# A change to a kernel

A Trainium2 kernel in raw Bass. Each change is traced through the code before it is run; then its result is given, and at the end why.

## The inputs

From the reference program:

~~~python
kernel_name = 'mk_flamingo_gated_d2_seqx_r8_54fc59'
~~~

The reference program's inputs, by name, type and shape:

~~~text
x: float32 [8, 128, 256]
fside_S2_0: float32 [128]
ctx_2048: float32 [8, 128, 256]
mask_Bx1x2048_fk1: float32 [8, 1, 256]
g_xattn: float32 [2]
g_ffn: float32 [2]
L0_xattn_k: float32 [16, 256]
L0_ffn_kernel: float32 [256, 256]
L0_ffn_bias: float32 [256]
L1_xattn_Wq: float32 [128, 128]
L1_xattn_bq: float32 [128]
L1_xattn_Wk: float32 [128, 128]
L1_xattn_bk: float32 [128]
L1_xattn_Wv: float32 [128, 128]
L1_xattn_bv: float32 [128]
L1_ffn_gate_w: float32 [8, 256]
L1_ffn_w_gate: float32 [8, 256, 176]
L1_ffn_w_up: float32 [8, 256, 176]
L1_ffn_w_down: float32 [8, 176, 256]
L1_ffn_sw_gate: float32 [256, 704]
L1_ffn_sw_up: float32 [256, 704]
L1_ffn_sw_down: float32 [704, 256]
L1_ffn_shared_gate_w: float32 [256, 1]
~~~

## The kernel

This version passes the check below. Parts that the changes do not touch are left out, as marked.

~~~python
import concourse.bass as bass
from concourse import mybir
from contextlib import ExitStack
B, TOK, L = 8, 128, 256
NH0, HD0 = 16, 8
NH1, HD1 = 16, 8
NE, EI, SI = 8, 176, 704
NI = NE * EI + SI
NCH = -(-NI // 128)
WCOLS = 2 * 128 + 2 * 128 + L + 128
NEG = 1000000.0
QMAX = 127.0
ROUND = 12582912.0
EPS = 1e-05
NU = 2 * B
HU = NH1 // 2
def flamingo_program(nc, x, ctx, ctxT, mask, maskT, kpad, skip, gains, kern, biasq, wqkvT, bqk, bv,
                     routerT, wpack, ident_d, heads_d, earlier_d, out):
    f32, f32r, bf16 = mybir.dt.float32, mybir.dt.float32r, mybir.dt.bfloat16
    ALU, ACT, AX = mybir.AluOpType, mybir.ActivationFunctionType, mybir.AxisListType
    ds = bass.ds
    stack = ExitStack()
    with stack:
        def sb(name, shape, dt=f32):
            return stack.enter_context(nc.sbuf_tensor(name, shape, dt))
        def sem(name):
            return stack.enter_context(nc.semaphore(name))
        X = sb("X", [128, B, L])
        C = sb("C", [128, B, L])
        XN = sb("XN", [128, B, L])
        CT = sb("CT", [128, 2, B, TOK])
        VT = sb("VT", [128, 2, B, TOK])
        OT = sb("OT", [128, 2, B, TOK])
        CG = sb("CG", [128, B, L])
        T = sb("T", [128, 4, L])
        KVP = sb("KVP", [128, 4, 1024])
        ident = sb("ident", [128, 128])
# ... lines 38 to 57 left out
        MB = sb("MB", [128, B, L])
        msk = sb("msk", [B, L])
        HI = sb("HI", [128, B, L], f32r)
        LO = sb("LO", [128, B, L], f32r)
        VA = sb("VA", [128, 2 * B, NH1, 16])
        VR = sb("VR", [128, 2, 2, NH1, 16])
        QS = [sb(f"QS{j}", [128, HU, L], f32r) for j in range(4)]
        KS = [sb(f"KS{j}", [128, HU, L], f32r) for j in range(4)]
        negm = sb("negm", [128, 2, HU, 2])
        mT = sb("mT", [16, 2, 2, 128], f32r)
        osb = sb("osb", [128, 2, 4, L])
        rden = sb("rden", [128, 2, L])
        def row(t):
            return t.rearrange("p h l -> p (h l)")
# ... lines 72 to 75 left out
        nd = T[:, :, :].rearrange("p (r s) l -> p r s l", r=2)
        qb = T[:, :, :].rearrange("p j l -> p (j l)").bitcast(bf16).rearrange("p (b l) -> p b l", b=B)
        qbT = VR[:, :, :, :, :].rearrange("p r k h c -> p (r k h c)").bitcast(bf16).rearrange("p (k b t) -> p k b t", k=2, b=B)
        CR = VA[:, 0:B, :, :].rearrange("p b h c -> p (b h c)").rearrange("p (k b t) -> p k b t", k=2, b=B)
        KF = OT[:, :, :, :].rearrange("p k b t -> p (k b t)")
        VF = VT[:, :, :, :].rearrange("p k b t -> p (k b t)")
        QF = row(CG[:, :, :])
        AQ = row(QS[3][0:B, 0:6, :]).rearrange("p (r l) -> p r l", r=6)
        AK = row(KS[3][0:B, 0:6, :]).rearrange("p (r l) -> p r l", r=6)
        EXPS = [KVP[:, 2 * r:2 * r + 2, :].rearrange("p a n -> p (a n)") for r in range(2)]
        XT = VT
        XTH = row(HI[:, :, :]).rearrange("p (k t) -> p k t", k=2)
        XTL = row(LO[:, :, :]).rearrange("p (k t) -> p k t", k=2)
        WST = [KVP[:, r, 0:WCOLS] for r in range(2)]
        SIL = [KVP[:, 2, r * 512:(r + 1) * 512] for r in range(2)]
        TU = [KVP[:, 3, r * 512:(r + 1) * 512] for r in range(2)]
        HH = [osb[:, 0, 2 * r:2 * r + 2, :].rearrange("p a l -> p (a l)") for r in range(2)]
        WHI = [row(QS[r][:, :, :])[:, 0:WCOLS] for r in range(2)]
        WLO = [row(KS[r][:, :, :])[:, 0:768] for r in range(2)]
        HHI = [row(QS[2][:, :, :])[:, r * 512:(r + 1) * 512] for r in range(2)]
        HLO = [row(KS[2][:, :, :])[:, r * 512:(r + 1) * 512] for r in range(2)]
        CBT = row(QS[3][:, :, :])[:, 0:1024]
        ZR = row(KS[3][:, :, :])[:, 0:512]
# ... lines 99 to 101 left out
        LG = sb("LG", [128, B, NE + 1])
        EX = sb("EX", [128, B, NE])
        early = sb("early", [128, NE, NE])
        rank = sb("rank", [128, B, NE])
        CB = sb("CB", [128, B, NE + 1])
        PS = stack.enter_context(nc.psum_tensor("PS", [128, 8, 512], f32))
        def banks(a, n):
            return PS[:, a:a + n, :].rearrange("p a c -> p (a c)")
        def scratch(name, shape):
            return nc.dram_tensor(name, shape, f32, kind="Internal").ap()
        q_dram = scratch("q_dram", [2, 128, B * L])
        k_dram = scratch("k_dram", [2, 128, B * L])
        aq_dram = scratch("aq_dram", [B, 6, L])
        ak_dram = scratch("ak_dram", [B, 6, L])
        m_dram = scratch("m_dram", [NU, 2, 16, 128])
        o_dram = scratch("o_dram", [B, 2, 128, L])
        names = """x_in ctx_in ctxT_in consts_in kern_in attn_in mask_in router_in
            consts_done wq_done tanh_done var_done rstd_done xn_done vt_ps vt_done vc_done g_ps cg_done
            dstep astep pstep kt_ps diag_done sk_ps kq_done kv_done y_ps yx_done ot_part ot_ps x1_done
            kp_ps k_done k_hi k_lo k_out vp_ps v_t v_done va_ones aux_done aux_out zeroed mq_done
            xq_t xq_done qT_ps qT_done f_ps x2_done q_ps q_done q_hi q_lo q_out
            s_ps s_used mx_done mt_done m_out e_ps p_done pv_done o_sb o_out
            vr_done rden_done x3_done xt_ps xt_done xth_done xtl_done l_ps l_done l_exp cb_done
            cbt_ps cbt_done cbt_zero acc_zero zr_done whi_done wlo_done w_used
            guc_g guc_u guc_c sil_done t_done h_done hhi_done hlo_done down_done y_done out_done""".split()
        S = {n: sem(n) for n in names}
        T_in = [sem(f"T_in{j}") for j in range(4)]
        st_in = [sem(f"st_in{j}") for j in range(4)]
        m_in = [sem(f"m_in{j}") for j in range(4)]
        w_in = [sem(f"w_in{j}") for j in range(2)]
        nd_in = [sem(f"nd_in{j}") for j in range(2)]
        block = stack.enter_context(nc.Block())
        def need(eng, name, n):
            if not (isinstance(n, int) and n <= 0):
                eng.wait_ge(S[name], n)
        def after(eng, ins, name, n):
            ins.then_inc(S[name], 1)
            eng.wait_ge(S[name], n)
        class Steps:
            def __init__(self, eng, name):
                self.eng, self.name, self.n = eng, name, 0
            def tick(self, ins):
                ins.then_inc(S[self.name], 1)
                self.n += 1
            def sync(self):
                self.eng.wait_ge(S[self.name], self.n)
            def link(self, ins):
                self.tick(ins)
                self.sync()
        @block.sync
        def _(sp):
# ... lines 153 to 156 left out
            def load_T(i):
                for j in range(4):
                    need(sp, "y_ps", 4 * i + j - 3)
                    sp.dma_start(T[:, j, :], shifted[ds(4 * i + j, 1), :, :].rearrange("h p l -> (h p) l")).then_inc(T_in[j], 16)
            load_T(0)
            with sp.Fori(1, NH0 // 4) as i:
                load_T(i)
            sp.wait_ge(S["aux_done"], 13)
            sp.dma_start(aq_dram, AQ.bitcast(f32)).then_inc(S["aux_out"], 16)
            sp.dma_start(ak_dram, AK.bitcast(f32)).then_inc(S["aux_out"], 16)
            sp.wait_ge(S["k_hi"], 4)
            sp.dma_start(k_dram[0], row(HI[:, :, :]).bitcast(f32)).then_inc(S["k_out"], 16)
            sp.wait_ge(S["k_lo"], 4)
            sp.dma_start(k_dram[1], row(LO[:, :, :]).bitcast(f32)).then_inc(S["k_out"], 16)
            sp.wait_ge(S["q_hi"], 4)
            sp.dma_start(q_dram[0], row(HI[:, :, :]).bitcast(f32)).then_inc(S["q_out"], 16)
            sp.wait_ge(S["q_lo"], 4)
            sp.dma_start(q_dram[1], row(LO[:, :, :]).bitcast(f32)).then_inc(S["q_out"], 16)
            sp.wait_ge(S["k_out"], 32)
            sp.wait_ge(S["q_out"], 32)
            sp.wait_ge(S["aux_out"], 32)
            sp.wait_ge(S["zeroed"], 8)
            def halves(src, b, half):
                v = src.rearrange("s (d h) n -> (s d) h n", h=NH1)
                return v[:, half * HU:(half + 1) * HU, ds(b * L, L)]
            def load_stack(i, j):
                b, half = 2 * i + j // 2, j % 2
                need(sp, "e_ps", 8 * (4 * i + j - 3))
                q, k = halves(q_dram, b, half), halves(k_dram, b, half)
                sp.dma_start(QS[j][0:16, :, :].bitcast(f32), q).then_inc(st_in[j], 16)
                sp.dma_start(QS[j][16:24, :, :].bitcast(f32), q[8:16]).then_inc(st_in[j], 16)
                sp.dma_start(QS[j][24:32, :, :].bitcast(f32), q[0:8]).then_inc(st_in[j], 16)
                sp.dma_start(KS[j][0:16, :, :].bitcast(f32), k).then_inc(st_in[j], 16)
                sp.dma_start(KS[j][16:32, :, :].bitcast(f32), k).then_inc(st_in[j], 16)
                for dst, src in ((QS, aq_dram), (KS, ak_dram)):
                    rows = src[ds(b, 1), :, :].rearrange("b r t -> (b r) t").unsqueeze(1).to_broadcast([6, HU, L])
                    sp.dma_start(dst[j][32:38, :, :].bitcast(f32), rows).then_inc(st_in[j], 16)
            def move_max(i, j):
                u = 4 * i + j
                sp.wait_ge(S["mt_done"], 2 * u + 2)
                sp.dma_start(m_dram[ds(u, 1)].rearrange("u r s t -> (u r) s t"), mT[:, j % 2, :, :].bitcast(f32)).then_inc(S["m_out"], 16)
                sp.wait_ge(S["m_out"], 16 * u + 16)
                sp.dma_start(QS[j][36:38, :, :].bitcast(f32).rearrange("p h (c t) -> p (h c) t", c=2),
                             m_dram[ds(u, 1)].rearrange("u r s t -> (u s) r t")).then_inc(m_in[j], 16)
            def store_o(b, r):
                sp.wait_ge(S["o_sb"], 4 * b + 4)
                for g in range(4):
                    for s in range(2):
                        dst = o_dram[ds(b, 1), s].rearrange("b (a c d) t -> (b c) d a t", a=4, c=4)[g]
                        sp.dma_start(dst, osb[32 * g + 8 * s:32 * g + 8 * s + 8, r, :, :]).then_inc(S["o_out"], 16)
            def load_nd(b, r):
                sp.wait_ge(S["o_out"], 128 * b + 128)
                need(sp, "x3_done", 3 * (b - 1) + 1)
                sp.dma_start(nd[:, r, :, :], o_dram[ds(b, 1)].rearrange("b s c t -> (b c) s t")).then_inc(nd_in[r], 16)
            for j in range(4):
                load_stack(0, j)
            move_max(0, 0)
            move_max(0, 1)
            def sp_unit(i, j, first, last):
                b = 2 * i + j // 2
                if j % 2 == 0 and not (first and j == 0):
                    store_o(b - 1, (j // 2 + 1) % 2)
                if not last:
                    load_stack(i + 1, j)
                if not (last and j >= 2):
                    move_max(i + (j + 2) // 4, (j + 2) % 4)
                if j % 2 == 1 and not (first and j == 1):
                    load_nd(b - 1, (j // 2 + 1) % 2)
            for j in range(4):
# ... lines 226 to 232 left out
            load_nd(B - 1, 1)
            sp.wait_ge(S["x3_done"], 3 * B + 1)
            def load_w(i, r):
                need(sp, "whi_done", 2 * i + r - 1)
                need(sp, "wlo_done", 2 * i + r - 1)
                sp.dma_start(WST[r], wpack[ds(2 * i + r, 1), :, :].rearrange("c p n -> (c p) n")).then_inc(w_in[r], 16)
# ... lines 239 to 249 left out
        def _(act):
# ... lines 251 to 278 left out
            for n in range(4):
                act.wait_ge(S["q_done"], n + 1)
                act.activation(row(HI[:, :, :])[:, n * 512:(n + 1) * 512], QF[:, n * 512:(n + 1) * 512], ACT.Copy).then_inc(S["q_hi"], 1)
            def exps(i, j, q):
                u = 4 * i + j
                for g in range(4):
                    act.wait_ge(S["e_ps"], 8 * u + 4 * q + g + 1)
                    if g == 0:
                        need(act, "pv_done", 2 * u + q - 1)
                    act.activation(EXPS[q][:, 512 * g:512 * g + 512], PS[:, 4 + g % 2, :], ACT.Exp).then_inc(S["p_done"], 1)
            def evac_o(i, j, q):
                u, grp = 4 * i + j, 2 * (j % 2) + q
                act.wait_ge(S["pv_done"], 2 * u + q + 1)
                if grp == 0:
                    need(act, "o_out", 128 * (2 * i + j // 2 - 1))
                act.activation(osb[:, j // 2, grp, :], PS[:, 6 + q, 0:L], ACT.Copy).then_inc(S["o_sb"], 1)
            def act_unit(i, j, first):
                exps(i, j, 0)
                if not (first and j == 0):
                    evac_o(i + (j - 1) // 4, (j - 1) % 4, 1)
                exps(i, j, 1)
                evac_o(i, j, 0)
# ... lines 301 to 315 left out
            def split_w(i, r):
                c = 2 * i + r
                act.wait_ge(w_in[r], 16 * i + 16)
                need(act, "down_done", 2 * (c - 1))
                act.activation(WHI[r], WST[r], ACT.Copy).then_inc(S["whi_done"], 1)
            def act_group(i, m):
                n = 4 * i + m
                act.wait_ge(S["guc_g"], n + 1)
                need(act, "t_done", n - 1)
                act.activation(SIL[m % 2], PS[:, 4 + (3 * m) % 4, :], ACT.Silu).then_inc(S["sil_done"], 1)
            def act_hi(i, m):
                n = 4 * i + m
                act.wait_ge(S["h_done"], n + 1)
                need(act, "down_done", n - 1)
                act.activation(HHI[m % 2], HH[m % 2], ACT.Copy).then_inc(S["hhi_done"], 1)
            def act_chunks(i, first=False, last=False):
                for m in range(2 if last else 4):
                    if not (last and m == 1) and m % 2 == 1:
                        split_w(i + (m + 1) // 4, ((m + 1) // 2) % 2)
                    act_group(i, m)
                    act_hi(i, m)
# ... lines 337 to 342 left out
        def _(pool):
            ps = Steps(pool, "pstep")
            def power(k):
                pool.wait_ge(S["var_done"], k)
                pool.tensor_tensor(rstd[:, :], ve[:, :], mhalf[:, :], ALU.pow).then_inc(S["rstd_done"], 1)
# ... lines 348 to 355 left out
            def products(i):
                for j in range(4):
                    h = 4 * i + j
                    need(pool, "y_ps", h - 1)
                    v = vt16[:, :, ds(h * HD0, HD0)].unsqueeze(2).to_broadcast([128, 2 * B, HD0, HD0])
                    c = cr16[:, :, ds(h * HD0, HD0)].unsqueeze(3).to_broadcast([128, 2 * B, HD0, HD0])
                    o = KVP[:, j % 2, :].rearrange("p (n j i) -> p n j i", n=2 * B, j=HD0)
                    pool.tensor_tensor(o, v, c, ALU.mult).then_inc(S["kv_done"], 1)
# ... lines 364 to 368 left out
            def a(ins):
                aux[0] += 1
                after(pool, ins, "aux_done", aux[0])
# ... lines 372 to 380 left out
            a(pool.tensor_tensor(AK[:, 1, :], mtmp[:, 1, :], AK[:, 0, :].bitcast(f32), ALU.subtract))
            a(pool.tensor_tensor(AK[:, 3, :], mtmp[:, 1, :], AK[:, 0, :].bitcast(f32), ALU.subtract))
            a(pool.memset(AK[:, 4:6, :].bitcast(f32), 1.0))
            a(pool.memset(VA[:, :, :, 8:16], 1.0))
            power(2)
            for n in range(4):
                c = slice(n * 512, (n + 1) * 512)
                pool.wait_ge(S["k_hi"], n + 1)
                pool.tensor_tensor(row(LO[:, :, :])[:, c], KF[:, c], row(HI[:, :, :])[:, c].bitcast(f32), ALU.subtract).then_inc(S["k_lo"], 1)
            pool.wait_ge(S["v_t"], 4)
            for n in range(4):
                v = VF[:, n * 512:(n + 1) * 512].rearrange("p (n h d) -> p n h d", n=4, h=NH1)
                m = smt[:, 4 * n:4 * n + 4].unsqueeze(2).unsqueeze(3).to_broadcast([128, 4, NH1, HD1])
                pool.tensor_tensor(VA[:, 4 * n:4 * n + 4, :, 0:HD1], v, m, ALU.mult).then_inc(S["v_done"], 1)
            pool.wait_ge(S["aux_out"], 32)
            for t in QS + KS:
                pool.memset(row(t[:, :, :]).bitcast(f32), 0.0).then_inc(S["zeroed"], 1)
            power(3)
            pool.wait_ge(S["k_out"], 32)
            for n in range(4):
                c = slice(n * 512, (n + 1) * 512)
                pool.wait_ge(S["q_hi"], n + 1)
                pool.tensor_tensor(row(LO[:, :, :])[:, c], QF[:, c], row(HI[:, :, :])[:, c].bitcast(f32), ALU.subtract).then_inc(S["q_lo"], 1)
            pool.wait_ge(S["tanh_done"], 1)
            after(pool, pool.tensor_scalar(row(MB[:, :, :]), row(MB[:, :, :]), tg[:, 1:2], None, ALU.mult), "x3_done", 1)
            pool.wait_ge(S["v_done"], 4)
            def copy_v(b, r):
                need(pool, "pv_done", 4 * (b - 1))
                pool.tensor_copy(VR[:, r, :, :, :].rearrange("p k h c -> p (k h c)"),
                                 VA[:, ds(2 * b, 2), :, :].rearrange("p k h c -> p (k h c)")).then_inc(S["vr_done"], 1)
            def add_attention(b, r):
                pool.wait_ge(S["rden_done"], b + 1)
                n = nd[:, r, 0, :]
                after(pool, pool.tensor_tensor(n, n, rden[:, r, :], ALU.mult), "x3_done", 3 * b + 2)
                after(pool, pool.tensor_tensor(n, n, MB[:, ds(b, 1), :].rearrange("p b l -> p (b l)"), ALU.mult), "x3_done", 3 * b + 3)
                xb = X[:, ds(b, 1), :].rearrange("p b l -> p (b l)")
                pool.tensor_tensor(xb, xb, n, ALU.add).then_inc(S["x3_done"], 1)
            copy_v(0, 0)
            copy_v(1, 1)
            def pool_pair(i):
                for r in range(2):
                    copy_v(2 * i + r, r)
                    add_attention(2 * i + r - 2, r)
# ... lines 424 to 431 left out
            def split_low(i, r):
                c = 2 * i + r
                pool.wait_ge(S["whi_done"], c + 1)
                pool.tensor_tensor(WLO[r], WST[r][:, 0:768], WHI[r][:, 0:768].bitcast(f32), ALU.subtract).then_inc(S["wlo_done"], 1)
# ... lines 436 to 442 left out
        def _(dve):
            st = Steps(dve, "dstep")
            link, tick = st.link, st.tick
            def backwards(t):
                return t.rearrange("p b (k l) -> p b k l", k=2)[:, :, :, 127::-1]
            def layer_norm(k):
                for b in range(B):
                    tick(dve.bn_stats(bst[:, b, :], X[:, b, :]))
                st.sync()
                for b in range(B):
                    tick(dve.bn_aggr(mv[:, b, :], bst[:, b, :]))
                st.sync()
                dve.tensor_scalar(ve[:, :], mv[:, :, 1], EPS, None, ALU.add).then_inc(S["var_done"], 1)
                dve.wait_ge(S["rstd_done"], k)
                for b in range(B):
                    xb = X[:, b:b + 1, :]
                    xb, o = (backwards(xb), XN[:, b:b + 1, :].rearrange("p b (k l) -> p b k l", k=2)) if k == 1 else (xb, XN[:, b:b + 1, :])
                    dve.tensor_scalar(o, xb, mv[:, b, 0:1], rstd[:, b:b + 1],
                                      ALU.subtract, ALU.mult).then_inc(S["xn_done"], 1)
            def scale_of(amax, scale, inv, zero):
                link(dve.tensor_scalar(zero, amax, 0.0, None, ALU.is_equal))
                link(dve.scalar_tensor_tensor(out=scale, in0=amax, scalar=1.0 / QMAX, in1=zero, op0=ALU.mult, op1=ALU.add))
                if inv is not None:
                    link(dve.reciprocal(inv, scale))
# ... lines 467 to 499 left out
            def gate_rows(i):
                for j in range(4):
                    h, r = 4 * i + j, j % 2
                    dve.wait_ge(S["y_ps"], h + 1)
                    need(dve, "ot_part", h - 1)
                    c = ct16[:, :, ds(h * HD0, HD0)].unsqueeze(2).to_broadcast([128, 2 * B, HD0, HD0])
                    y = banks(2 * r, 2).rearrange("p (n j i) -> p n j i", n=2 * B, j=HD0)
                    yx = KVP[:, 2 + r, :].rearrange("p (n j i) -> p n j i", n=2 * B, j=HD0)
                    after(dve, dve.tensor_tensor(yx, y, c, ALU.mult), "yx_done", h + 1)
                    dve.tensor_reduce(ot16[:, :, ds(h * HD0, HD0)], yx, AX.X, ALU.add).then_inc(S["ot_part"], 1)
# ... lines 510 to 564 left out
            st.sync()
            dve.tensor_tensor(row(X[:, :, :]), row(X[:, :, :]), QF, ALU.add).then_inc(S["x2_done"], 1)
            dve.wait_ge(S["x2_done"], 1)
            layer_norm(3)
# ... lines 569 to 571 left out
                dve.wait_ge(S["q_ps"], n + 1)
                dve.scalar_tensor_tensor(out=QF[:, c], in0=PS[:, n, :], scalar=bqk_sb[:, 0:1], in1=row(MB[:, :, :])[:, c],
                                         op0=ALU.add, op1=ALU.mult).then_inc(S["q_done"], 1)
            def maxima(i, j):
                u = 4 * i + j
                for k in range(4):
                    dve.wait_ge(S["s_ps"], 5 * u + k + 1)
                    if k == 0:
                        need(dve, "s_ps", 5 * (u - 1))
                    half, hb = k // 2, 4 * (k % 2)
                    after(dve, dve.tensor_reduce(negm[:, j % 2, hb:hb + 4, half], banks(2 * ((5 * j + k) % 2), 2).rearrange("p (h s) -> p h s", h=4),
                                                 AX.X, ALU.max, negate=True), "s_used", 4 * u + k + 1)
            def split_max(i, j):
                u = 4 * i + j
                dve.wait_ge(S["s_ps"], 5 * u + 5)
                need(dve, "m_out", 16 * (u - 1))
                src = banks(2 * ((5 * j + 4) % 2), 1)[0:16, 0:128]
                after(dve, dve.tensor_copy(mT[:, j % 2, 0, :], src), "mt_done", 2 * u + 1)
                dve.tensor_tensor(mT[:, j % 2, 1, :], src, mT[:, j % 2, 0, :].bitcast(f32), ALU.subtract).then_inc(S["mt_done"], 1)
            def reciprocal_of(i, r):
                b = 2 * i + r
                dve.wait_ge(nd_in[r], 16 * i + 16)
                dve.reciprocal(rden[:, r, :], nd[:, r, 1, :]).then_inc(S["rden_done"], 1)
            dve.wait_ge(S["q_done"], 4)
            for j in range(2):
                maxima(0, j)
                split_max(0, j)
            def dve_unit(i, j, first, last):
                if not (last and j >= 2):
                    i2, j2 = i + (j + 2) // 4, (j + 2) % 4
                    maxima(i2, j2)
                    split_max(i2, j2)
                if j % 2 == 0 and not first:
                    reciprocal_of(i - 1, j // 2)
            for j in range(4):
                dve_unit(0, j, True, False)
            with dve.Fori(1, B // 2 - 1) as i:
                for j in range(4):
# ... lines 610 to 612 left out
            reciprocal_of(B // 2 - 1, 0)
            reciprocal_of(B // 2 - 1, 1)
            dve.wait_ge(S["x3_done"], 3 * B + 1)
            dve.wait_ge(S["q_out"], 32)
            layer_norm(4)
            xt = VF.rearrange("p (k t) -> p k t", k=2)
            for n in range(4):
                c = slice((n % 2) * 512, (n % 2 + 1) * 512)
                dve.wait_ge(S["xt_done"], n + 1)
                after(dve, dve.tensor_copy(XTH[:, n // 2, c], xt[:, n // 2, c]), "xth_done", n + 1)
                dve.tensor_tensor(XTL[:, n // 2, c], xt[:, n // 2, c], XTH[:, n // 2, c].bitcast(f32), ALU.subtract).then_inc(S["xtl_done"], 1)
            dve.wait_ge(S["l_ps"], 1)
            link(dve.tensor_copy(LG[:, :, :], PS[:, 4, 0:B * (NE + 1)].rearrange("p (b e) -> p b e", b=B)))
            lg = LG[:, :, 0:NE]
            after(dve, dve.tensor_reduce(small[:, 14, :], lg, AX.X, ALU.max), "l_done", 1)
            after(dve, dve.tensor_tensor(EX[:, :, :], lg, small[:, 14, :].unsqueeze(2).to_broadcast([128, B, NE]), ALU.subtract), "l_done", 2)
# ... lines 629 to 643 left out
            dve.tensor_tensor(CB[:, :, 0:NE], EX[:, :, :], small[:, 15, :].unsqueeze(2).to_broadcast([128, B, NE]), ALU.mult).then_inc(S["cb_done"], 1)
            dve.wait_ge(S["cbt_done"], 1)
            dve.tensor_tensor(CBT[32:32 + NE + 1, :], banks(5, 2)[0:NE + 1, :], CBT[0:NE + 1, :].bitcast(f32), ALU.subtract).then_inc(S["cbt_done"], 1)
            def gate_hidden(i, m):
                n = 4 * i + m
                dve.wait_ge(S["sil_done"], n + 1)
                dve.wait_ge(S["guc_u"], n + 1)
                after(dve, dve.tensor_tensor(TU[m % 2], SIL[m % 2], PS[:, 4 + (3 * m + 1) % 4, :], ALU.mult), "t_done", n + 1)
                dve.wait_ge(S["guc_c"], n + 1)
                need(dve, "hlo_done", n - 1)
                dve.tensor_tensor(HH[m % 2], TU[m % 2], PS[:, 4 + (3 * m + 2) % 4, :], ALU.mult).then_inc(S["h_done"], 1)
                dve.wait_ge(S["hhi_done"], n + 1)
                need(dve, "down_done", n - 1)
                dve.tensor_tensor(HLO[m % 2], HH[m % 2], HHI[m % 2].bitcast(f32), ALU.subtract).then_inc(S["hlo_done"], 1)
# ... lines 658 to 669 left out
        def _(pe):
# ... lines 671 to 693 left out
            def convolve(i):
                for j in range(4):
                    h, r = 4 * i + j, j % 2
                    pe.wait_ge(T_in[j], 16 * i + 16)
                    pe.wait_ge(S["kv_done"], h + 1)
                    need(pe, "yx_done", h - 1)
                    kv = KVP[:, r, :].rearrange("p (k n) -> p k n", k=2)
                    near, far = T[:, j, 0:128], T[:, j, 128:256]
                    mm(PS[:, 2 * r, :], near, kv[:, 0, :], start=True, stop=True)
                    mm(PS[:, 2 * r + 1, :], far, kv[:, 0, :], start=True, stop=False)
                    mm(PS[:, 2 * r + 1, :], near, kv[:, 1, :], start=False, stop=True).then_inc(S["y_ps"], 1)
# ... lines 705 to 741 left out
            for n in range(4):
                pe.wait_ge(S["xn_done"], 2 * B + 2 * n + 2)
                mm(PS[:, n, :], W3[:, 0, :], row(XN[:, :, :])[:, n * 512:(n + 1) * 512], start=True, stop=True).then_inc(S["q_ps"], 1)
            def max_tile(i, j, k):
                u = 4 * i + j
                if k == 0:
                    pe.wait_ge(st_in[j], 112 * i + 112)
                need(pe, *(("s_used", 4 * u), ("mt_done", 2 * u), ("s_used", 4 * u + 1), ("s_used", 4 * u + 2))[k])
                for n in range(4):
                    h, half = 4 * (k % 2) + n, k // 2
                    last = mm(banks(2 * ((5 * j + k) % 2), 2)[:, n * L:(n + 1) * L], QS[j][:, h, half * 128:(half + 1) * 128],
                              KS[j][:, h, :], start=True, stop=True)
                last.then_inc(S["s_ps"], 1)
            def turn_max(i, j):
                u = 4 * i + j
                pe.wait_ge(S["s_used"], 4 * u + 4)
                pe.transpose(banks(2 * ((5 * j + 4) % 2), 1)[0:16, 0:128], negm[:, j % 2, :, :].rearrange("p h c -> p (h c)"),
                             ident[:, :]).then_inc(S["s_ps"], 1)
            def scores(i, j, q):
                u = 4 * i + j
                if q == 0:
                    pe.wait_ge(m_in[j], 16 * i + 16)
                for g in range(4):
                    need(pe, "p_done", 8 * u + 4 * q + g - 1)
                    for k in range(2):
                        last = mm(PS[:, 4 + g % 2, k * L:(k + 1) * L], KS[j][:, 4 * q + g, k * 128:(k + 1) * 128],
                                  QS[j][:, 4 * q + g, :], start=True, stop=True)
                    last.then_inc(S["e_ps"], 1)
            def weigh(i, j, q):
                u = 4 * i + j
                if q == 0 and j % 2 == 0:
                    pe.wait_ge(S["vr_done"], 2 * i + j // 2 + 1)
                pe.wait_ge(S["p_done"], 8 * u + 4 * q + 4)
                need(pe, "o_sb", 2 * u + q - 1)
                for k in range(2):
                    for g in range(4):
                        h = 8 * (j % 2) + 4 * q + g
                        last = mm(PS[32 * g:32 * g + 16, 6 + q, 0:L], VR[:, (j // 2) % 2, k, h, :],
                                  EXPS[q][:, 512 * g + k * L:512 * g + (k + 1) * L], start=(k == 0), stop=(k == 1))
                last.then_inc(S["pv_done"], 1)
            def pe_unit(i, j, first, last):
                more = not (last and j >= 2)
                i2, j2 = i + (j + 2) // 4, (j + 2) % 4
                if more:
                    max_tile(i2, j2, 0)
                    max_tile(i2, j2, 1)
                scores(i, j, 0)
                if more:
                    max_tile(i2, j2, 2)
                if not (first and j == 0):
                    weigh(i + (j - 1) // 4, (j - 1) % 4, 1)
                if more:
                    max_tile(i2, j2, 3)
                scores(i, j, 1)
                weigh(i, j, 0)
                if more:
                    turn_max(i2, j2)
            pe.wait_ge(S["q_done"], 4)
            for j in range(2):
                for k in range(4):
                    max_tile(0, j, k)
                turn_max(0, j)
            for j in range(4):
                pe_unit(0, j, True, False)
            with pe.Fori(1, B // 2 - 1) as i:
# ... lines 807 to 811 left out
            for n in range(4):
                k = n // 2
                for b in range(4 * (n % 2), 4 * (n % 2) + 4):
                    pe.wait_ge(S["xn_done"], 3 * B + b + 1)
                    last = pe.transpose(PS[:, n, (b % 4) * 128:(b % 4 + 1) * 128], XN[:, b, k * 128:(k + 1) * 128], ident[:, :])
                last.then_inc(S["xt_ps"], 1)
            pe.wait_ge(S["xt_done"], 4)
            pe.wait_ge(S["router_in"], 32)
# ... lines 820 to 849 left out
            def down(i, m):
                n, r, t = 4 * i + m, m // 2, m % 2
                pe.wait_ge(S["hhi_done"], n + 1)
                pe.wait_ge(S["hlo_done"], n + 1)
                for b in range(4):
                    o = PS[:, 2 * t + b // 2, (b % 2) * L:(b % 2 + 1) * L]
                    c = slice(128 * b, 128 * b + 128)
                    mm(o, HHI[m % 2][:, c], WHI[r][:, 512:768], start=False, stop=False, skip_group_check=True)
                    mm(o, HHI[m % 2][:, c], WLO[r][:, 512:768], start=False, stop=False, skip_group_check=True)
                    last = mm(o, HLO[m % 2][:, c], WHI[r][:, 512:768], start=False, stop=False, skip_group_check=True)
                last.then_inc(S["down_done"], 1)
            def pe_chunks(i):
                for m in range(4):
                    gate_up(i + (m + 1) // 4, (m + 1) % 4)
                    down(i, m)
# ... lines 865 to 871 left out
def kernel(**inputs):
# ... lines 873 to 879 left out
    def hidden(experts, shared):
        w = np.concatenate([experts.transpose(1, 0, 2).reshape(L, NE * EI), shared, np.zeros((L, pad), f)], 1)
        return w.reshape(2, 128, NCH, 128).transpose(2, 1, 0, 3).reshape(NCH, 128, 256)
# ... lines 883 to 906 left out
    args = [nc.dram_tensor(n, v.shape, mybir.dt.from_np(v.dtype), kind="ExternalInput").ap() for n, v in arrays.items()]
    out = nc.dram_tensor("out", (B, TOK, L), mybir.dt.float32, kind="ExternalOutput").ap()
# ... lines 909 to 912 left out
~~~

## The check

Each version is built for the chip and then run in the instruction-level simulator with its race detector on. The run must end, and the outputs must be finite and agree with the reference within bounds. A version can fail by a data race, a semaphore race, a deadlock, NaN or inf, wrong values, a read of memory that it has not written, or a refusal by the build. The simulator fills memory that was never written with NaN and refuses most reads of bytes that still belong to an earlier tile. The race detector takes semaphore waits and drains, with what follows from them, as order. Queue order serves between TensorE's matmuls and transposes, except in the row-tile case below; on another engine it does not order a compute instruction's write after an earlier compute instruction's read, whatever the distance. It also counts as data races, when nothing orders them, two engines on one PSUM bank and 32-partition quadrant, reads included; two matmuls from different row tiles of one tiling mode into one bank and quadrant; and two Pool instructions in which different Q7 cores both read or both write the same 16 partitions, the cores being counted from each operand's start partition. A wait on an engine's compute instruction covers its earlier compute instructions. Most reads of SBUF or PSUM bytes last written under another tensor's name are refused, padding included.

## Change 1, to the kernel above

~~~diff
--- before.py
+++ after.py
@@ -109,19 +109,18 @@
             return PS[:, a:a + n, :].rearrange("p a c -> p (a c)")
         def scratch(name, shape):
             return nc.dram_tensor(name, shape, f32, kind="Internal").ap()
-        q_dram = scratch("q_dram", [2, 128, B * L])
-        k_dram = scratch("k_dram", [2, 128, B * L])
+        q_dram = scratch("q_dram", [B, 3, 128, L])
+        k_dram = scratch("k_dram", [B, 2, 128, L])
         aq_dram = scratch("aq_dram", [B, 6, L])
         ak_dram = scratch("ak_dram", [B, 6, L])
-        m_dram = scratch("m_dram", [NU, 2, 16, 128])
-        o_dram = scratch("o_dram", [B, 2, 128, L])
+        o_dram = scratch("o_dram", [B, 128, 2, L])
         names = """x_in ctx_in ctxT_in consts_in kern_in attn_in mask_in router_in
             consts_done wq_done tanh_done var_done rstd_done xn_done vt_ps vt_done vc_done g_ps cg_done
             dstep astep pstep kt_ps diag_done sk_ps kq_done kv_done y_ps yx_done ot_part ot_ps x1_done
             kp_ps k_done k_hi k_lo k_out vp_ps v_t v_done va_ones aux_done aux_out zeroed mq_done
             xq_t xq_done qT_ps qT_done f_ps x2_done q_ps q_done q_hi q_lo q_out
-            s_ps s_used mx_done mt_done m_out e_ps p_done pv_done o_sb o_out
-            vr_done rden_done x3_done xt_ps xt_done xth_done xtl_done l_ps l_done l_exp cb_done
+            s_ps s_used mx_done mt_done e_ps p_done pv_done o_sb o_out
+            vr_done turned rden_done x3_done xt_ps xt_done xth_done xtl_done l_ps l_done l_exp cb_done
             cbt_ps cbt_done cbt_zero acc_zero zr_done whi_done wlo_done w_used
             guc_g guc_u guc_c sil_done t_done h_done hhi_done hlo_done down_done y_done out_done""".split()
         S = {n: sem(n) for n in names}
@@ -137,6 +136,10 @@
         def after(eng, ins, name, n):
             ins.then_inc(S[name], 1)
             eng.wait_ge(S[name], n)
+        def tile_bank(j, k):
+            return 2 * ((5 * j + (k or -1)) % 2)
+        def turn_bank(j):
+            return 2 * ((j + 1) % 2)
         class Steps:
             def __init__(self, eng, name):
                 self.eng, self.name, self.n = eng, name, 0
@@ -164,62 +167,58 @@
             sp.wait_ge(S["aux_done"], 13)
             sp.dma_start(aq_dram, AQ.bitcast(f32)).then_inc(S["aux_out"], 16)
             sp.dma_start(ak_dram, AK.bitcast(f32)).then_inc(S["aux_out"], 16)
+            def store_part(dst, part, src):
+                return sp.dma_start(dst[:, part].rearrange("b p t -> p b t"), src[:, :, :].bitcast(f32))
             sp.wait_ge(S["k_hi"], 4)
-            sp.dma_start(k_dram[0], row(HI[:, :, :]).bitcast(f32)).then_inc(S["k_out"], 16)
+            store_part(k_dram, 0, HI).then_inc(S["k_out"], 16)
             sp.wait_ge(S["k_lo"], 4)
-            sp.dma_start(k_dram[1], row(LO[:, :, :]).bitcast(f32)).then_inc(S["k_out"], 16)
+            store_part(k_dram, 1, LO).then_inc(S["k_out"], 16)
             sp.wait_ge(S["q_hi"], 4)
-            sp.dma_start(q_dram[0], row(HI[:, :, :]).bitcast(f32)).then_inc(S["q_out"], 16)
+            store_part(q_dram, 0, HI).then_inc(S["q_out"], 16)
+            store_part(q_dram, 2, HI).then_inc(S["q_out"], 16)
             sp.wait_ge(S["q_lo"], 4)
-            sp.dma_start(q_dram[1], row(LO[:, :, :]).bitcast(f32)).then_inc(S["q_out"], 16)
+            store_part(q_dram, 1, LO).then_inc(S["q_out"], 16)
             sp.wait_ge(S["k_out"], 32)
-            sp.wait_ge(S["q_out"], 32)
+            sp.wait_ge(S["q_out"], 48)
             sp.wait_ge(S["aux_out"], 32)
             sp.wait_ge(S["zeroed"], 8)
-            def halves(src, b, half):
-                v = src.rearrange("s (d h) n -> (s d) h n", h=NH1)
-                return v[:, half * HU:(half + 1) * HU, ds(b * L, L)]
+            def stack_rows(src, parts, b, half, n):
+                v = bass.AP(src.tensor, half * HU * L, [[128 * L, parts * (B - 1) + n], [NH1 * L, 2 * HD1], [1, HU * L]])
+                return v[ds(parts * b, n), :, :]
             def load_stack(i, j):
                 b, half = 2 * i + j // 2, j % 2
                 need(sp, "e_ps", 8 * (4 * i + j - 3))
-                q, k = halves(q_dram, b, half), halves(k_dram, b, half)
-                sp.dma_start(QS[j][0:16, :, :].bitcast(f32), q).then_inc(st_in[j], 16)
-                sp.dma_start(QS[j][16:24, :, :].bitcast(f32), q[8:16]).then_inc(st_in[j], 16)
-                sp.dma_start(QS[j][24:32, :, :].bitcast(f32), q[0:8]).then_inc(st_in[j], 16)
-                sp.dma_start(KS[j][0:16, :, :].bitcast(f32), k).then_inc(st_in[j], 16)
-                sp.dma_start(KS[j][16:32, :, :].bitcast(f32), k).then_inc(st_in[j], 16)
+                sp.dma_start(QS[j][0:32, :, :].bitcast(f32), stack_rows(q_dram, 3, b, half, 2)).then_inc(st_in[j], 16)
+                for r in range(2):
+                    sp.dma_start(KS[j][16 * r:16 * r + 16, :, :].bitcast(f32), stack_rows(k_dram, 2, b, half, 1)).then_inc(st_in[j], 16)
                 for dst, src in ((QS, aq_dram), (KS, ak_dram)):
                     rows = src[ds(b, 1), :, :].rearrange("b r t -> (b r) t").unsqueeze(1).to_broadcast([6, HU, L])
                     sp.dma_start(dst[j][32:38, :, :].bitcast(f32), rows).then_inc(st_in[j], 16)
             def move_max(i, j):
-                u = 4 * i + j
-                sp.wait_ge(S["mt_done"], 2 * u + 2)
-                sp.dma_start(m_dram[ds(u, 1)].rearrange("u r s t -> (u r) s t"), mT[:, j % 2, :, :].bitcast(f32)).then_inc(S["m_out"], 16)
-                sp.wait_ge(S["m_out"], 16 * u + 16)
-                sp.dma_start(QS[j][36:38, :, :].bitcast(f32).rearrange("p h (c t) -> p (h c) t", c=2),
-                             m_dram[ds(u, 1)].rearrange("u r s t -> (u s) r t")).then_inc(m_in[j], 16)
+                sp.wait_ge(S["mt_done"], 2 * (4 * i + j) + 2)
+                for s in range(2):
+                    sp.dma_start(QS[j][36 + s:37 + s, :, :].bitcast(f32).rearrange("p h (c t) -> p (h c) t", c=2),
+                                 mT[:, j % 2, s, :].bitcast(f32)).then_inc(m_in[j], 16)
             def store_o(b, r):
                 sp.wait_ge(S["o_sb"], 4 * b + 4)
-                for g in range(4):
-                    for s in range(2):
-                        dst = o_dram[ds(b, 1), s].rearrange("b (a c d) t -> (b c) d a t", a=4, c=4)[g]
-                        sp.dma_start(dst, osb[32 * g + 8 * s:32 * g + 8 * s + 8, r, :, :]).then_inc(S["o_out"], 16)
+                for c in range(4):
+                    dst = o_dram[ds(b, 1)].rearrange("b (a c d) s t -> (b c) (d s) a t", a=4, c=4)[c]
+                    sp.dma_start(dst, osb[32 * c:32 * c + 16, r, :, :]).then_inc(S["o_out"], 16)
             def load_nd(b, r):
-                sp.wait_ge(S["o_out"], 128 * b + 128)
+                sp.wait_ge(S["o_out"], 64 * b + 64)
                 need(sp, "x3_done", 3 * (b - 1) + 1)
-                sp.dma_start(nd[:, r, :, :], o_dram[ds(b, 1)].rearrange("b s c t -> (b c) s t")).then_inc(nd_in[r], 16)
+                sp.dma_start(nd[:, r, :, :], o_dram[ds(b, 1)].rearrange("b c s t -> (b c) s t")).then_inc(nd_in[r], 16)
             for j in range(4):
                 load_stack(0, j)
             move_max(0, 0)
-            move_max(0, 1)
             def sp_unit(i, j, first, last):
                 b = 2 * i + j // 2
+                if not (last and j == 3):
+                    move_max(i + (j + 1) // 4, (j + 1) % 4)
                 if j % 2 == 0 and not (first and j == 0):
                     store_o(b - 1, (j // 2 + 1) % 2)
                 if not last:
                     load_stack(i + 1, j)
-                if not (last and j >= 2):
-                    move_max(i + (j + 2) // 4, (j + 2) % 4)
                 if j % 2 == 1 and not (first and j == 1):
                     load_nd(b - 1, (j // 2 + 1) % 2)
             for j in range(4):
@@ -290,7 +289,7 @@
                 u, grp = 4 * i + j, 2 * (j % 2) + q
                 act.wait_ge(S["pv_done"], 2 * u + q + 1)
                 if grp == 0:
-                    need(act, "o_out", 128 * (2 * i + j // 2 - 1))
+                    need(act, "o_out", 64 * (2 * i + j // 2 - 1))
                 act.activation(osb[:, j // 2, grp, :], PS[:, 6 + q, 0:L], ACT.Copy).then_inc(S["o_sb"], 1)
             def act_unit(i, j, first):
                 exps(i, j, 0)
@@ -381,7 +380,7 @@
             a(pool.tensor_tensor(AK[:, 1, :], mtmp[:, 1, :], AK[:, 0, :].bitcast(f32), ALU.subtract))
             a(pool.tensor_tensor(AK[:, 3, :], mtmp[:, 1, :], AK[:, 0, :].bitcast(f32), ALU.subtract))
             a(pool.memset(AK[:, 4:6, :].bitcast(f32), 1.0))
-            a(pool.memset(VA[:, :, :, 8:16], 1.0))
+            a(pool.memset(VA[:, :, :, :].rearrange("p n h (d s) -> p n h d s", s=2)[:, :, :, :, 1], 1.0))
             power(2)
             for n in range(4):
                 c = slice(n * 512, (n + 1) * 512)
@@ -391,7 +390,8 @@
             for n in range(4):
                 v = VF[:, n * 512:(n + 1) * 512].rearrange("p (n h d) -> p n h d", n=4, h=NH1)
                 m = smt[:, 4 * n:4 * n + 4].unsqueeze(2).unsqueeze(3).to_broadcast([128, 4, NH1, HD1])
-                pool.tensor_tensor(VA[:, 4 * n:4 * n + 4, :, 0:HD1], v, m, ALU.mult).then_inc(S["v_done"], 1)
+                o = VA[:, 4 * n:4 * n + 4, :, :].rearrange("p n h (d s) -> p n h d s", s=2)[:, :, :, :, 0]
+                pool.tensor_tensor(o, v, m, ALU.mult).then_inc(S["v_done"], 1)
             pool.wait_ge(S["aux_out"], 32)
             for t in QS + KS:
                 pool.memset(row(t[:, :, :]).bitcast(f32), 0.0).then_inc(S["zeroed"], 1)
@@ -572,37 +572,44 @@
                 dve.wait_ge(S["q_ps"], n + 1)
                 dve.scalar_tensor_tensor(out=QF[:, c], in0=PS[:, n, :], scalar=bqk_sb[:, 0:1], in1=row(MB[:, :, :])[:, c],
                                          op0=ALU.add, op1=ALU.mult).then_inc(S["q_done"], 1)
-            def maxima(i, j):
+            def maximum(i, j, k):
                 u = 4 * i + j
-                for k in range(4):
-                    dve.wait_ge(S["s_ps"], 5 * u + k + 1)
-                    if k == 0:
-                        need(dve, "s_ps", 5 * (u - 1))
-                    half, hb = k // 2, 4 * (k % 2)
-                    after(dve, dve.tensor_reduce(negm[:, j % 2, hb:hb + 4, half], banks(2 * ((5 * j + k) % 2), 2).rearrange("p (h s) -> p h s", h=4),
-                                                 AX.X, ALU.max, negate=True), "s_used", 4 * u + k + 1)
+                dve.wait_ge(S["s_ps"], 4 * u + k + 1)
+                if k == 0:
+                    need(dve, "turned", u - 1)
+                half, hb = k // 2, 4 * (k % 2)
+                dve.tensor_reduce(negm[:, j % 2, hb:hb + 4, half], banks(tile_bank(j, k), 2).rearrange("p (h s) -> p h s", h=4),
+                                  AX.X, ALU.max, negate=True).then_inc(S["s_used"], 1)
             def split_max(i, j):
                 u = 4 * i + j
-                dve.wait_ge(S["s_ps"], 5 * u + 5)
-                need(dve, "m_out", 16 * (u - 1))
-                src = banks(2 * ((5 * j + 4) % 2), 1)[0:16, 0:128]
+                dve.wait_ge(S["turned"], u + 1)
+                if not (isinstance(i, int) and i == 0 and j < 2):
+                    dve.wait_ge(m_in[(j + 2) % 4], 32 * (i + j // 2))
+                src = PS[0:16, turn_bank(j), 0:128]
                 after(dve, dve.tensor_copy(mT[:, j % 2, 0, :], src), "mt_done", 2 * u + 1)
                 dve.tensor_tensor(mT[:, j % 2, 1, :], src, mT[:, j % 2, 0, :].bitcast(f32), ALU.subtract).then_inc(S["mt_done"], 1)
             def reciprocal_of(i, r):
-                b = 2 * i + r
                 dve.wait_ge(nd_in[r], 16 * i + 16)
                 dve.reciprocal(rden[:, r, :], nd[:, r, 1, :]).then_inc(S["rden_done"], 1)
             dve.wait_ge(S["q_done"], 4)
-            for j in range(2):
-                maxima(0, j)
-                split_max(0, j)
+            for k in range(4):
+                maximum(0, 0, k)
+            maximum(0, 1, 0)
+            split_max(0, 0)
+            for k in range(1, 4):
+                maximum(0, 1, k)
             def dve_unit(i, j, first, last):
-                if not (last and j >= 2):
-                    i2, j2 = i + (j + 2) // 4, (j + 2) % 4
-                    maxima(i2, j2)
-                    split_max(i2, j2)
+                def max_ahead(k):
+                    if not (last and j >= 2):
+                        maximum(i + (j + 2) // 4, (j + 2) % 4, k)
+                max_ahead(0)
+                if not (last and j == 3):
+                    split_max(i + (j + 1) // 4, (j + 1) % 4)
+                max_ahead(1)
+                max_ahead(2)
                 if j % 2 == 0 and not first:
                     reciprocal_of(i - 1, j // 2)
+                max_ahead(3)
             for j in range(4):
                 dve_unit(0, j, True, False)
             with dve.Fori(1, B // 2 - 1) as i:
@@ -613,7 +620,7 @@
             reciprocal_of(B // 2 - 1, 0)
             reciprocal_of(B // 2 - 1, 1)
             dve.wait_ge(S["x3_done"], 3 * B + 1)
-            dve.wait_ge(S["q_out"], 32)
+            dve.wait_ge(S["q_out"], 48)
             layer_norm(4)
             xt = VF.rearrange("p (k t) -> p k t", k=2)
             for n in range(4):
@@ -745,28 +752,26 @@
             def max_tile(i, j, k):
                 u = 4 * i + j
                 if k == 0:
-                    pe.wait_ge(st_in[j], 112 * i + 112)
-                need(pe, *(("s_used", 4 * u), ("mt_done", 2 * u), ("s_used", 4 * u + 1), ("s_used", 4 * u + 2))[k])
+                    pe.wait_ge(st_in[j], 80 * i + 80)
+                need(pe, *(("s_used", 4 * u - 1), ("s_used", 4 * u + 1), ("mt_done", 2 * u), ("s_used", 4 * u + 2))[k])
                 for n in range(4):
                     h, half = 4 * (k % 2) + n, k // 2
-                    last = mm(banks(2 * ((5 * j + k) % 2), 2)[:, n * L:(n + 1) * L], QS[j][:, h, half * 128:(half + 1) * 128],
+                    last = mm(banks(tile_bank(j, k), 2)[:, n * L:(n + 1) * L], QS[j][:, h, half * 128:(half + 1) * 128],
                               KS[j][:, h, :], start=True, stop=True)
                 last.then_inc(S["s_ps"], 1)
             def turn_max(i, j):
                 u = 4 * i + j
                 pe.wait_ge(S["s_used"], 4 * u + 4)
-                pe.transpose(banks(2 * ((5 * j + 4) % 2), 1)[0:16, 0:128], negm[:, j % 2, :, :].rearrange("p h c -> p (h c)"),
-                             ident[:, :]).then_inc(S["s_ps"], 1)
-            def scores(i, j, q):
-                u = 4 * i + j
-                if q == 0:
-                    pe.wait_ge(m_in[j], 16 * i + 16)
-                for g in range(4):
-                    need(pe, "p_done", 8 * u + 4 * q + g - 1)
-                    for k in range(2):
-                        last = mm(PS[:, 4 + g % 2, k * L:(k + 1) * L], KS[j][:, 4 * q + g, k * 128:(k + 1) * 128],
-                                  QS[j][:, 4 * q + g, :], start=True, stop=True)
-                    last.then_inc(S["e_ps"], 1)
+                pe.transpose(PS[0:16, turn_bank(j), 0:128], negm[:, j % 2, :, :].rearrange("p h c -> p (h c)"),
+                             ident[:, :]).then_inc(S["turned"], 1)
+            def score(i, j, g):
+                if g == 0:
+                    pe.wait_ge(m_in[j], 32 * i + 32)
+                need(pe, "p_done", 8 * (4 * i + j) + g - 1)
+                for k in range(2):
+                    last = mm(PS[:, 4 + g % 2, k * L:(k + 1) * L], KS[j][:, g, k * 128:(k + 1) * 128],
+                              QS[j][:, g, :], start=True, stop=True)
+                last.then_inc(S["e_ps"], 1)
             def weigh(i, j, q):
                 u = 4 * i + j
                 if q == 0 and j % 2 == 0:
@@ -780,27 +785,33 @@
                                   EXPS[q][:, 512 * g + k * L:512 * g + (k + 1) * L], start=(k == 0), stop=(k == 1))
                 last.then_inc(S["pv_done"], 1)
             def pe_unit(i, j, first, last):
-                more = not (last and j >= 2)
-                i2, j2 = i + (j + 2) // 4, (j + 2) % 4
-                if more:
-                    max_tile(i2, j2, 0)
-                    max_tile(i2, j2, 1)
-                scores(i, j, 0)
-                if more:
-                    max_tile(i2, j2, 2)
+                def max_ahead(k):
+                    if not (last and j >= 2):
+                        max_tile(i + (j + 2) // 4, (j + 2) % 4, k)
+                score(i, j, 0)
+                score(i, j, 1)
+                max_ahead(0)
+                if not (last and j == 3):
+                    turn_max(i + (j + 1) // 4, (j + 1) % 4)
+                score(i, j, 2)
                 if not (first and j == 0):
                     weigh(i + (j - 1) // 4, (j - 1) % 4, 1)
-                if more:
-                    max_tile(i2, j2, 3)
-                scores(i, j, 1)
+                score(i, j, 3)
+                max_ahead(1)
+                score(i, j, 4)
+                score(i, j, 5)
+                max_ahead(2)
+                score(i, j, 6)
                 weigh(i, j, 0)
-                if more:
-                    turn_max(i2, j2)
+                score(i, j, 7)
+                max_ahead(3)
             pe.wait_ge(S["q_done"], 4)
-            for j in range(2):
-                for k in range(4):
-                    max_tile(0, j, k)
-                turn_max(0, j)
+            for k in range(4):
+                max_tile(0, 0, k)
+            max_tile(0, 1, 0)
+            turn_max(0, 0)
+            for k in range(1, 4):
+                max_tile(0, 1, k)
             for j in range(4):
                 pe_unit(0, j, True, False)
             with pe.Fori(1, B // 2 - 1) as i:
~~~

### Trace

1. Hunks, in order.
 - DRAM: `q_dram` becomes `[B,3,128,L]`, `k_dram` `[B,2,128,L]`, `o_dram` `[B,128,2,L]`. `m_dram` and `m_out` go and `turned` comes.
 - Helpers `tile_bank`, `turn_bank` choose PS banks 0..3.
 - SP: `store_part`, `q_out` 48, `stack_rows`, `st_in` with five DMAs, direct `move_max` (two DMAs on `m_in[j]`), `store_o` with four DMAs, `load_nd`, and `move_max` one unit ahead.
 - ACT: `o_out` step 64.
 - Pool: VA holds value and one interleaved.
 - DVE: `maximum`, `split_max` a unit later, `q_out` 48.
 - PE: `max_tile` waits, `turn_max`, `score`, a new interleaving.

2. DRAM stores. `dst[:, part].rearrange("b p t -> p b t")` is [128,8,256], as is HI. Parts are hi, lo, hi for q and hi, lo for k. Three q stores give 48, and both SP and DVE wait for 48. HI and LO are read only before that.

3. Are the overlapping rows of `stack_rows` right and in bounds? The feature is p = 16d + h. Steps are 128L per slab and 16L per row, with 16 rows and so two slabs. For q, n=2 gives slabs (3b,3b+1) and (3b+1,3b+2): hi, lo, lo, hi. The old stack was 0:16 = hi, lo, then `q[8:16]` = lo, `q[0:8]` = hi: identical. For b=7, half=1 the end is 22·128L + 15·16L + 8L + 8L = 3072L, exactly 24 slabs. For k, 15 entries end at slab 15 of 0..15. A source may repeat elements, by the Trainium skill's DMA page.

4. Shapes. The destination `QS[j][0:32,:,:]` is [32,8,256], the source [2,16,2048]; both have 65536 elements in the same flat order. `move_max` pairs [1,16,128] with [16,128], 2048 each. Does the builder demand equal shapes? The Trainium skill's DMA page mentions copies whose two sides' dims are split differently, and the partition stays in dim 0 on each SBUF side. Whether this builder takes these pairs is a remaining risk, not a finding. Row order (h c) in mT matches `p (h c) t` in QS, and s=0/1 goes to rows 36/37.

5. PSUM rotation. `tile_bank` parities: k=0 → j+1, k=1 → j+1, k=2 → j, k=3 → j+1; `turn_bank` → j+1. Prologue on PE: max(0,0..3) = 1,1,0,1; max(1,0) = 0; turn(0) = 1; max(1,1..3) = 0,1,0. Unit 0: max(2,0) = 1, turn(1) = 0, then 1,0,1. Unit 1: 0,1,0,1,0. The pairs alternate after the first two.
 - k=0 of u reuses the pair of max2(u-1), whose reader gives `s_used` 4u-1: the wait.
 - turn(u) follows max3(u), reader 4u+4: the wait.
 - k=1 reuses k=0: 4u+1.
 - k=2 reuses turn(u-1): `mt_done` 2u.
 - k=3 reuses k=1: 4u+2.
 For u=0: k=1 waits 1, k=2 takes untouched pair 0 after `q_done` 4, k=3 waits 2. For u=15 the values 59, 61, 30, 62 hold likewise. No bank has two engines at once.

6. negm. `maximum` k=0 waits `turned` u-1, which is turn(u-2), the last reader of that half. The inner `after` wait is gone, but the maxima write disjoint columns, and turn waits `s_used` 4u+4.

7. mT. Can split_max(u) overwrite a source still being moved? Its predecessor is u-2. For j=2,3 the wait is `m_in[j-2]` ≥ 32(i+1), for j=0,1 `m_in[j+2]` ≥ 32i; u=4 gives `m_in[2]` ≥ 32, both DMAs of u=2. u=0,1 have no predecessor. That DMA itself followed `mt_done`, so the earlier DVE read of mT is also ordered before the write.

8. Could two rounds mix on `m_in[j]`? move_max(u+4) needs split_max(u+4), after DVE's split_max(u+2), which waited for u's full 32, and after PE's score(u,0), which precedes turn(u+4). So no increment of the next round can meet an old wait. Each wait is for a complete multiple of 32.

9. QS rows 36:38. load_stack(u) lands before max_tile(u) by `st_in` 80i+80 (1+2+2 DMAs). move_max(u) follows all four max tiles through `s_used`, turn and `mt_done`, and score waits `m_in` 32i+32. load_stack(u+4) waits `e_ps` 8(u+1), all eight scores of u.

10. Cycles. At unit u, PE needs m_in(u) from SP unit u-1, st_in(u+2) from SP unit u-2, and max3(u+1) read in DVE unit u-1. DVE runs max0(u+2), split(u+1), max1, max2, reciprocal, max3, the order of PE's tiles. SP's move_max(u+1) needs turn(u+1), which sits after score 1 and max0(u+2) only. score g waits `p_done` 8u+g-1. ACT's exps(u,0) waits `pv_done` 2u-1, evac(u-1,1) needs weigh(u-1,1), issued between scores 2 and 3 with `p_done` 8u and `o_sb` 2u-2. Then exps(u,1) frees scores 6 and 7, and of `p_done` weigh(u,0) needs only 8u+4. No loop among these.

11. The reciprocal, as DVE could block on it: unit (i,0) waits load_nd(2i-2) from SP unit (i-1,3), and unit (i,2) waits load_nd(2i-1) from SP (i,1). SP (i,1) needs store_o(2i-1), issued in SP (i,0), and `x3_done` of two batches back. PE unit (i,0)'s scores do not need max3 of DVE's same unit. The chain moves forward. In the last trip, unit 14 turns and moves 15, unit 15 does neither, on all three engines.

12. Output layout. VR column 2d+s is value for s=0, one for s=1; osb row is 32c+2d+s. `store_o` writes [16,4,L] into `(b c) (d s) a t`[c]; d step 2L and s step L merge. Channel = 32a+8c+d, with h = 4a+c. `load_nd` reads [128,2,L]: numerator, denominator. Four DMAs give 64 per batch; ACT's 64(b-1) covers store_o(b-2), and load_nd's full wait separates successive stores.

13. VA. The memset covers odd columns, the products even ones: together every column, under the name VA. The alias CR spans all 16 columns of heads in 0:B, so the old memset already needed its readers finished, and the new one stands at the same place. Four-dim patterns as before. Pool may touch SBUF.

14. Left out are lines 226 to 232, where SP's calls are partly printed, and any hidden use of `s_ps` or `q_out`; nothing is guessed about them.

15. Weighing: banks, counts, layouts and progress all close. The riskiest new access is the direct mT → QS[36:38] move, closed by `dve.wait_ge(m_in[(j + 2) % 4], 32 * (i + j // 2))` and `pe.wait_ge(m_in[j], 32 * i + 32)`. Unequal DMA shapes leave a small chance of refusal. The forecast is a pass.

Verdict before the run: it passes the check (chance of passing: 83 in 100).

### Result

The version passed the check.

## Why change 1 passed

A near version failed with a data race:

~~~text
PsumBankConflict: PSUM bank conflict (core 0): PE WRITE(PS) and the earlier Activation READ(PS) both use PSUM bank 6, partitions 0-31, and nothing orders them: the earlier instruction is Activation instruction #39 and engine PE is only synchronized with Activation instructions through #38.
Prior Instruction I-545 : ACT Activation wait:S[pv_done]>=1 out=[dt.float32@osb_set:[[2048, 128], [1, 256]]] in=[dt.float32@PS_set+3072:[[4096, 128], [1, 256]], 0, 1, 0] func=ActivationFunctionType.Copy  update:S[o_sb]++1
[cut]
~~~

From that version to this one (the hunks that bear on the fault; 3 others are left out):

~~~diff
--- before.py
+++ after.py
@@ -137,4 +137,8 @@
             ins.then_inc(S[name], 1)
             eng.wait_ge(S[name], n)
+        def tile_bank(j, k):
+            return 2 * ((5 * j + (k or -1)) % 2)
+        def turn_bank(j):
+            return 2 * ((j + 1) % 2)
         class Steps:
             def __init__(self, eng, name):
@@ -582,5 +586,5 @@
                 if not (isinstance(i, int) and i == 0 and j < 2):
                     dve.wait_ge(m_in[(j + 2) % 4], 32 * (i + j // 2))
-                src = PS[0:16, 6 + j % 2, L:L + 128]
+                src = PS[0:16, turn_bank(j), 0:128]
                 after(dve, dve.tensor_copy(mT[:, j % 2, 0, :], src), "mt_done", 2 * u + 1)
                 dve.tensor_tensor(mT[:, j % 2, 1, :], src, mT[:, j % 2, 0, :].bitcast(f32), ALU.subtract).then_inc(S["mt_done"], 1)
@@ -749,8 +754,8 @@
                 if k == 0:
                     pe.wait_ge(st_in[j], 80 * i + 80)
-                need(pe, "s_used", 4 * u + k - 1)
+                need(pe, *(("s_used", 4 * u - 1), ("s_used", 4 * u + 1), ("mt_done", 2 * u), ("s_used", 4 * u + 2))[k])
                 for n in range(4):
                     h, half = 4 * (k % 2) + n, k // 2
-                    last = mm(banks(2 * (k % 2), 2)[:, n * L:(n + 1) * L], QS[j][:, h, half * 128:(half + 1) * 128],
+                    last = mm(banks(tile_bank(j, k), 2)[:, n * L:(n + 1) * L], QS[j][:, h, half * 128:(half + 1) * 128],
                               KS[j][:, h, :], start=True, stop=True)
                 last.then_inc(S["s_ps"], 1)
@@ -758,6 +763,5 @@
                 u = 4 * i + j
                 pe.wait_ge(S["s_used"], 4 * u + 4)
-                need(pe, "mt_done", 2 * (u - 1))
-                pe.transpose(PS[0:16, 6 + j % 2, L:L + 128], negm[:, j % 2, :, :].rearrange("p h c -> p (h c)"),
+                pe.transpose(PS[0:16, turn_bank(j), 0:128], negm[:, j % 2, :, :].rearrange("p h c -> p (h c)"),
                              ident[:, :]).then_inc(S["turned"], 1)
             def score(i, j, g):
~~~

The easiest place to break was the PSUM home of the transposed maxima. The near version wrote them to `PS[0:16, 6 + j % 2, L:L + 128]`. Banks 6 and 7 also hold the output of `weigh`, which Activation copies out in `evac_o`, and separate columns do not help: the check counts any two engines on one bank and quadrant.

The message names I-545, the read of bank 6 waiting on `pv_done>=1`, which is `evac_o` of unit 0, q 0. PE was synchronized only through Activation #38. The PE write is likely `turn_max` of unit 2, in unit 1. The preceding `score` with g = 1 waits for `p_done` 8, and that comes before this copy. The near version's `mt_done` wait covers only DVE's reader.

This version writes `PS[0:16, turn_bank(j), 0:128]`, bank 0 or 2, which only DVE reads in this phase. The turn of unit u reuses the pair of max tile 3, covered by `s_used` 4u+4. Max tile 2 of the next unit reuses the turn's pair, covered by `("mt_done", 2 * u)`. `weigh` keeps banks 6 and 7, guarded by `o_sb`.

The bank rule comes from the stated check and the PSUM page, which reports hardware errors and wrong data for such a collision. The near version on a chip is not run.

The trace in hindsight. The forecast was right. Step 5 decided it: pairs 1,1,0,1 then 0, turn 1, then 0,1,0 recount correctly, as do 59, 61, 30 and 62 for unit 15.

Step 2 is false in "HI and LO are read only before that": after waiting for `q_out` 48, DVE reads HI's bytes again as `XTH[:, n // 2, c].bitcast(f32)`. The order that matters, stores before that overwrite, still holds.

The pass settles step 4's doubt: the builder accepts the DMAs whose two sides differ in shape. Step 10's finding of no cycle also stands in the simulator. Step 14 marks the left-out SP calls; the progress argument of steps 10 and 11 partly assumes them.

To carry over. When a PSUM result moves to another bank, list every other engine that reads or writes that bank and 32-partition quadrant, whatever the columns, and check that waits or drains, with what follows from them, order the result's writer and reader against each of them.
